# A change to a kernel

A Trainium2 kernel in raw Bass. Each change is traced through the code before it is run; then its result is given, and at the end why.

## The inputs

From the reference program:

~~~python
kernel_name = 'mk_flamingo_gated_d4_seqx_r8_73b3b2'
~~~

The reference program's inputs, by name, type and shape:

~~~text
x: float32 [8, 128, 512]
ctx_4096: float32 [8, 128, 512]
mask_Bx1x4096_ff1: float32 [8, 1, 512]
g_xattn: float32 [4]
g_ffn: float32 [4]
L0_xattn_Wq: float32 [64, 128]
L0_xattn_bq: float32 [64]
L0_xattn_Wk: float32 [64, 128]
L0_xattn_bk: float32 [64]
L0_xattn_Wv: float32 [64, 128]
L0_xattn_bv: float32 [64]
L0_xattn_Wo: float32 [128, 64]
L0_xattn_bo: float32 [128]
L0_ffn_w1: float32 [1376, 512]
L0_ffn_w2: float32 [1376, 512]
L0_ffn_w3: float32 [512, 1376]
L1_ffn_W_org: float32 [512, 512]
L1_ffn_lora_down: float32 [8, 512, 64]
L1_ffn_lora_up: float32 [8, 64, 512]
L1_ffn_lora_keys: float32 [8, 128]
L1_ffn_Wq: float32 [128, 512]
L2_xattn_Wq: float32 [1536, 512]
L2_xattn_Wk: float32 [384, 512]
L2_xattn_Wv: float32 [384, 512]
L2_xattn_Wo: float32 [512, 1536]
L2_ffn_W_base: float32 [512, 512]
L2_ffn_b_base: float32 [512]
L2_ffn_W_router: float32 [8, 512]
L2_ffn_A: float32 [8, 16, 512]
L2_ffn_B: float32 [8, 512, 16]
L3_xattn_wq: float32 [512, 512]
L3_xattn_wk: float32 [128, 512]
L3_xattn_wv: float32 [128, 512]
L3_xattn_wo: float32 [512, 512]
L3_xattn_ln_w: float32 [512]
L3_ffn_w_gate: float32 [1376, 512]
L3_ffn_w_up: float32 [1376, 512]
L3_ffn_w_down: float32 [512, 1376]
~~~

## The kernel

This version passes the check below. Parts that the changes do not touch are left out, as marked.

~~~python
from contextlib import ExitStack
import numpy as np
import concourse.bass as bass
from concourse import mybir
F32 = mybir.dt.float32
F16 = mybir.dt.float16
BF16 = mybir.dt.bfloat16
U32 = mybir.dt.uint32
ALU = mybir.AluOpType
ACT = mybir.ActivationFunctionType
AX = mybir.AxisListType
P = 128
NB = 8
D = 512
KT = D // P
EPS = 1e-5
def after(eng, sem, value):
    eng.wait_ge(sem, value)
    if not isinstance(value, int):
        eng.sem_inc(PASSED[str(eng.engine)], 1)
PASSED = {}
class Chip:
# ... lines 23 to 25 left out
        sb = self.sb
        self.x = sb("x_res", [P, NB, D])
        self.ctx_n = sb("ctx_nat", [P, NB, D])
        self.ctx_t = sb("ctx_tr", [P, KT, NB * P])
# ... lines 30 to 34 left out
        self.tanh_g = sb("tanh_g", [P, 8])
# ... lines 36 to 51 left out
    def sb(self, name, shape, dt=F32, ctx=None):
        return (ctx or self.ctx).enter_context(self.nc.sbuf_tensor(name, shape, dt))
    def sem(self, name, ctx=None):
        if ctx is None:
            return self.ctx.enter_context(self.nc.semaphore(name))
# ... lines 57 to 68 left out
    def x_at(self, b):
        return self.x[:, bass.ds(b, 1), :].rearrange("p a n -> p (a n)")
def row_stats(chip, dve, b, s_x, updates):
    after(dve, s_x, updates)
    chip.nc.vector.bn_stats(chip.ln_stats[:, bass.ds(b, 1), :], chip.x_at(b)).then_inc(chip.ln_sems["stats_ready"], 1)
def layernorm_all(chip, tag, transposed, loads=None, rms=False, prepare=None, scratch=None):
# ... lines 75 to 79 left out
    with ExitStack() as ctx:
        if transposed:
            hn = scratch if scratch is not None else chip.sb("ln_h" + tag, [P, 2, D], F32, ctx)
            ps = ctx.enter_context(nc.psum_tensor("ln_ps" + tag, [P, 2, D], F32))
# ... lines 84 to 170 left out
def load_inputs(chip):
    nc, a = chip.nc, chip.args
    with ExitStack() as ctx:
        ones = chip.sb("ones_f", [P, P], F32, ctx)
        with nc.Block() as block:
            @block.sync
            def _(sp):
# ... lines 178 to 180 left out
                sp.dma_start(chip.ctx_n[:, :, :], a["ctx"].rearrange("b p n -> p b n")).then_inc(chip.s_ctx, 16)
# ... lines 182 to 193 left out
            def _(act):
                act.wait_ge(chip.s_in, 16 * 3)
                nc.scalar.activation(chip.tanh_g[:], chip.gates[:], ACT.Tanh).then_inc(chip.s_tg, 1)
# ... lines 197 to 206 left out
def l0_attention(chip):
    nc, a = chip.nc, chip.args
    h_n = chip.hall[:, :].rearrange("p (b n) -> p b n", b=NB)
    with ExitStack() as ctx:
        sb = lambda n, s, d=F32: chip.sb("a0_" + n, s, d, ctx)
# ... lines 212 to 232 left out
        nmax = sb("neg_max", [P, P])
# ... lines 234 to 239 left out
        tmp = sb("tmp", [P, 2, D])
        s_w = sem("weights_landed")
        s_c = sem("consts_ready")
# ... lines 243 to 264 left out
        s_x = sem("x_updated")
# ... lines 266 to 270 left out
        with ExitStack() as pctx:
            ps = lambda n, s, d=F32: pctx.enter_context(nc.psum_tensor("a0_" + n, s, d))
# ... lines 273 to 277 left out
            with nc.Block() as block:
# ... lines 279 to 302 left out
                def _(pe):
# ... lines 304 to 306 left out
                    pe.sem_inc(s_raw, 2)
                    pe.sem_inc(s_qk, 2)
                    pe.sem_inc(s_or, 1)
                    pe.sem_inc(s_o, 1)
# ... lines 311 to 375 left out
                    def step(b, s, last=False):
                        n = b + 1
                        if not last:
                            proj(n, 0)
                            proj(n, 1)
                        scores_t(b, s, 0)
                        for k in range(H0):
                            if k + 1 < H0:
                                scores_t(b, s, k + 1)
                            pv(b, s, k)
                            if last:
                                continue
                            if k < 2:
                                proj(n, k + 2)
                            if k == 2:
                                v_proj(n)
                                scores(n, 1 - s, 0)
                            if k in (3, 5):
                                scores(n, 1 - s, k // 2 * 3 - 2)
                                scores(n, 1 - s, k // 2 * 3 - 1)
                            if k in (4, 6, 7):
                                scores(n, 1 - s, 3 if k == 4 else k)
                            if k == 7:
                                maxima_as_rows(n)
# ... lines 400 to 406 left out
                def _(act):
                    act.wait_ge(s_w, 16 * 7)
                    act.wait_ge(chip.s_ctx, 16 * (1 + KT))
                    def biased(b, g):
                        after(act, s_proj, b * 4 + (g + 1))
                        after(act, s_qk, b * 4 + (g + 1))
                        nc.scalar.activation(raw[:, g % 2, :], pproj[:, g % 2, :], ACT.Identity,
                                             bias=bqk[:, g:g + 1]).then_inc(s_raw, 1)
# ... lines 415 to 423 left out
                    def step(b, last=False):
                        if not last:
                            biased(b + 1, 0)
                            static_ctx(b + 1)
                            biased(b + 1, 1)
                        for k in range(H0):
                            exponentials(b, k)
                            if k in (1, 2) and not last:
                                biased(b + 1, k + 1)
                        after(act, s_pv, b * 8 + 8)
                        after(act, s_o, b + 1)
                        nc.scalar.copy(oraw[:, :], po[:, :]).then_inc(s_or, 1)
# ... lines 436 to 443 left out
                def _(dve):
# ... lines 445 to 448 left out
                    nc.vector.tensor_reduce(lo4, gv, AX.X, ALU.add).then_inc(s_c, 1)
# ... lines 450 to 455 left out
                    def second(b):
                        after(dve, s_or, b + 2)
                        nc.vector.reciprocal(rec[:, :], oraw[64:128, :]).then_inc(s_rec, 1)
# ... lines 459 to 461 left out
                    def first(b, s):
# ... lines 463 to 478 left out
                        for k in range(H0):
                            t, q = k // 4, k % 4
                            after(dve, s_sa, b * 8 + (k + 1))
                            nc.vector.tensor_reduce(nmax[:, 32 * q + 4 * t:32 * q + 4 * t + 4],
                                                    psa[:, k % 2, :].rearrange("p (n j) -> p n j", n=WN),
                                                    AX.X, ALU.max, negate=True).then_inc(s_max, 1)
# ... lines 485 to 494 left out
            with nc.Block() as block:
# ... lines 496 to 504 left out
                def _(pe):
                    pe.sem_inc(s_y, 2)
# ... lines 507 to 514 left out
                def _(dve):
                    dve.sem_inc(s_x, 2)
                    with dve.Fori(0, NB // 2) as pair:
                        for u in range(2):
# ... lines 519 to 524 left out
                            nc.vector.scalar_tensor_tensor(out=chip.x_at(b), in0=tmp[:, u, :],
                                                           scalar=chip.tanh_g[:, 0:1], in1=chip.x_at(b),
                                                           op0=ALU.mult, op1=ALU.add).then_inc(s_x, 1)
# ... lines 528 to 548 left out
def l0_ffn(chip):
# ... lines 550 to 562 left out
    with ExitStack() as ctx:
        sb = lambda n, s, d=F32: chip.sb("f0_" + n, s, d, ctx)
        sem = lambda n: chip.sem("f0_" + n, ctx)
        ps = lambda n, s, d=F32: ctx.enter_context(nc.psum_tensor("f0_" + n, s, d))
# ... lines 567 to 580 left out
        s_n = sem("normalized")
# ... lines 582 to 594 left out
        s_x = sem("x_updated")
# ... lines 596 to 613 left out
        with nc.Block() as block:
            @block.sync
            def _(sp):
                with sp.Fori(1, MT // 2) as i:
                    for u in range(2):
                        m = i * 2 + u
                        after(sp, s_sg, m * LEVELS - LEVELS)
                        sp.dma_start(wch[:, u, 0:D], w1[bass.ds(m * P, P), :]).then_inc(s_wl[u], 16)
                        sp.dma_start(wch[:, u, D:2 * D], w2[bass.ds(m * P, P), :]).then_inc(s_wl[u], 16)
                        sp.dma_start(wch[:, u, 2 * D:C], w3[:, bass.ds(m * D, D)]).then_inc(s_wl[u], 16)
# ... lines 624 to 629 left out
            def _(pe):
                pe.sem_inc(s_used, RING)
                pe.sem_inc(s_u, 2)
# ... lines 633 to 660 left out
                def step(m, u):
                    for k in range(LEVELS):
                        level(m + 1, k)
                        if k % 3 == 2:
                            gemm(m, u, k // 3)
                    for idx in (5, 6, 7):
                        gemm(m, u, idx)
                    transposed(m + 1, 0)
                    for idx in (8, 9, 10):
                        gemm(m, u, idx)
                    transposed(m + 1, 1)
                    for idx in range(11, 16):
                        gemm(m, u, idx)
# ... lines 674 to 688 left out
                step(0, 0)
                with pe.Fori(0, (MT - 3) // 2) as i:
                    for u in range(2):
                        step(i * 2 + (u + 1), 1 - u)
                step(MT - 2, 1)
# ... lines 694 to 698 left out
                for i in range(NB):
                    if i in (0, NB // 2):
                        pe.wait_ge(s_h, 2 * MT + 1 + i // (NB // 2))
                    if i >= 2:
                        pe.wait_ge(s_x, i - 1)
# ... lines 704 to 709 left out
            def _(act):
                act.sem_inc(s_sil, 2)
# ... lines 712 to 716 left out
                def w3_scaled(m, u):
                    after(act, s_used, m * LEVELS + (LEVELS + RING))
                    after(act, s_ams, m + 1)
                    for g in range((LAST3 if isinstance(m, int) and m == MT - 1 else D) // 64):
                        to = q3[:, bass.ds(m * D + 64 * g, 64)] if not isinstance(m, int) else \
# ... lines 722 to 732 left out
                def step(m, u):
                    silu(m, 0)
                    w3_scaled(m + 1, 1 - u)
                    stored(m + 1, 1 - u, 0)
                    stored(m + 1, 1 - u, 1)
                    silu(m, 1)
# ... lines 739 to 746 left out
                step(0, 0)
                with act.Fori(0, (MT - 3) // 2) as i:
                    for u in range(2):
                        step(i * 2 + (u + 1), 1 - u)
                step(MT - 2, 1)
# ... lines 752 to 757 left out
            def _(dve):
                dve.sem_inc(s_h, 2)
                def maxima(m, u, landed):
                    after(dve, s_wl[u], landed)
                    nc.vector.tensor_reduce(am[:, u, :], blocks(wch[:, u, :]), AX.X, ALU.max,
                                            apply_absolute_value=True).then_inc(s_am, 1)
                def normalized(m, u, first=False):
                    after(dve, s_am, m * 2 + 1)
                    nc.vector.tensor_scalar(rec[:, u, :], am[:, u, :], 1e-37, None, ALU.max).then_inc(s_am, 1)
                    after(dve, s_am, m * 2 + 2)
                    nc.vector.reciprocal(rec[:, u, :], rec[:, u, :]).then_inc(s_rec, 1)
                    if not first:
                        after(dve, s_q3, m - 1)
                    nc.vector.tensor_scalar(ams[:, u, :], am[:, u, :], CODE_UNIT, None, ALU.mult).then_inc(s_ams, 1)
                    after(dve, s_rec, m + 1)
                    nc.vector.tensor_tensor(blocks(wch[:, u, :]), blocks(wch[:, u, :]), per_block(rec[:, u, :], NBLK),
                                            ALU.mult).then_inc(s_n, 1)
# ... lines 775 to 788 left out
                def product(m, g):
# ... lines 790 to 792 left out
                    out = hid[0:r, m, g * D:(g + 1) * D] if isinstance(m, int) else \
                        hid[0:r, bass.ds(m, 1), g * D:(g + 1) * D].rearrange("p a n -> p (a n)")
                    nc.vector.tensor_tensor(out, pu[0:r, g, :], sil[0:r, g, :], ALU.mult).then_inc(s_h, 1)
                def step(m, u, landed, more=True):
                    sides(m + 1, 1 - u, range(0, 5))
                    if not (isinstance(m, int) and m == 0):
                        product(m - 1, 1)
                    sides(m + 1, 1 - u, range(5, LEVELS))
                    if more:
                        maxima(m + 2, u, landed)
                    scaled(m + 1, 1 - u)
                    if more:
                        normalized(m + 2, u)
                    product(m, 0)
                maxima(0, 0, 48)
                normalized(0, 0, first=True)
                sides(0, 0, range(LEVELS))
                maxima(1, 1, 48)
                scaled(0, 0, first=True)
                normalized(1, 1, first=True)
                step(0, 0, 96)
                with dve.Fori(0, (MT - 3) // 2) as i:
                    for u in range(2):
                        step(i * 2 + (u + 1), 1 - u, i * 48 + (96 + 48 * u))
                step(MT - 2, 1, None, more=False)
# ... lines 818 to 820 left out
                for b in range(NB):
                    dve.wait_ge(s_d, b + 1)
                    nc.vector.scalar_tensor_tensor(out=chip.x_at(b), in0=psum[:, b % 2, :], scalar=chip.tanh_g[:, 4:5],
                                                   in1=chip.x_at(b), op0=ALU.mult, op1=ALU.add).then_inc(s_x, 1)
                    row_stats(chip, dve, b, s_x, b + 1)
# ... lines 826 to 836 left out
def l2_attention_weights(chip):
    r = chip.regA
    q, kv = HEADS2 * HD2, KV2 * HD2
    o1 = KT * q
    o2, o3 = o1 + KT * kv, o1 + 2 * KT * kv
# ... lines 842 to 844 left out
            r[:, o3:o3 + q // P * D].rearrange("p (k o) -> p k o", k=q // P))
def l2_attention_loads(chip):
    wq, wk, wv, wo = l2_attention_weights(chip)
    a, landed, loads = chip.args, chip.s_l2a, []
    for k in range(KT):
        raw_k = a["l2_wk"][:, k, :].rearrange("p (r u d) -> p u r d", r=KV2, d=32)
        raw_q = a["l2_wq"][:, k, :].rearrange("p (r g u d) -> p u g r d", r=KV2, d=32, u=U2)
        for u in range(U2):
            loads.append((wk[:, k, u * P:(u + 1) * P].rearrange("p (r d) -> p r d", d=32), raw_k[:, u], landed))
            for g in range(HEADS2 // KV2):
                at = (u * (HEADS2 // KV2) + g) * P
                loads.append((wq[:, k, at:at + P].rearrange("p (r d) -> p r d", d=32), raw_q[:, u, g], landed))
    return loads + [(wv, a["l2_wv"], landed), (wo, a["l2_wo"], landed)]
U2 = HD2 // 32
L2_LOADS = KT * U2 * (1 + HEADS2 // KV2) + 2
H1, C1 = 8, 16
def l1_attention(chip):
    nc = chip.nc
    layernorm_all(chip, "a1", transposed=False, loads=l1_ffn_loads(chip) + l2_attention_loads(chip))
    h_n = chip.hall[:, :].rearrange("p (b n) -> p b n", b=NB)
    KW = P + H1
    with ExitStack() as ctx:
# ... lines 867 to 878 stand in the diff
        drec = sb("den_rec", [P, 2, KT, H1])
        tmp = sb("tmp", [P, 2, D])
        s_c = sem("const_ready")
        s_k = sem("head_columns_ready")
        s_nmx = sem("neg_max_ready")
        s_ek = sem("exp_k_ready")
        s_eq = sem("exp_q_ready")
        s_tr = sem("k_transposed")
        s_kt = sem("k_t_ready")
        s_krec = sem("k_rec_ready")
        s_kvp = sem("kv_product_ready")
        s_kv = sem("kv_ready")
        s_out = sem("out_ready")
        s_dr = sem("den_rec_ready")
        s_t = sem("tmp_ready")
        s_y = sem("y_ready")
        s_x = sem("x_updated")
        with nc.Block() as block:
            @block.gpsimd
            def _(pool):
                nc.gpsimd.memset(same[:], 1.0).then_inc(s_c, 1)
                v = same[:, :].rearrange("p (g e) -> p g e", g=H1)
                pool.wait_ge(s_c, 1)
                nc.gpsimd.affine_select(out=v, in_=v, compare_op=ALU.is_ge, fill=0.0, base=0,
                                        pattern=[[-C1, H1], [0, C1]], channel_multiplier=1).then_inc(s_c, 1)
                pool.wait_ge(s_c, 2)
                nc.gpsimd.affine_select(out=v, in_=v, compare_op=ALU.is_ge, fill=0.0, base=C1 - 1,
                                        pattern=[[C1, H1], [0, C1]], channel_multiplier=-1).then_inc(s_c, 1)
            @block.scalar
            def _(act):
                with act.Fori(0, NB // 2) as pair:
# ... lines 910 to 940 stand in the diff
                        after(pe, s_kv, b + 1)
                        for k in range(KT):
# ... lines 943 to 983 stand in the diff
                        nc.vector.reciprocal(drec[:, u, :, :], pout[:, u, :, P:KW]).then_inc(s_dr, 1)
                        after(dve, s_dr, b + 1)
                        nc.vector.tensor_tensor(tmp[:, u, :].rearrange("p (k g e) -> p k g e", k=KT, g=H1),
# ... lines 987 to 1002 stand in the diff
    layernorm_all(chip, "f1", transposed=True)
    h_t = chip.hall[:, :].rearrange("p (k t) -> p k t", k=KT)
    worg, down, up, wq, keys = l1_ffn_weights(chip)
    with ExitStack() as ctx:
        sb = lambda n, s, d=F32: chip.sb("f1_" + n, s, d, ctx)
        sem = lambda n: chip.sem("f1_" + n, ctx)
        ps = lambda n, s, d=F32: ctx.enter_context(nc.psum_tensor("f1_" + n, s, d))
        psc, phl, pout = ps("ps_score", [P, 2, D]), ps("ps_hl", [P, 2, D]), ps("ps_out", [P, 2, D])
        ones = sb("ones", [P, P])
        hs = sb("h_b", [P, 2, KT, P])
        hm = sb("h_sum", [P, 2, KT])
        qb = sb("q_bcast", [P, 2, P])
        nmx = sb("neg_max", [P, 2, 1])
        e8 = sb("exp", [P, 2, E1])
        es = sb("exp_sum", [P, 2, 1])
        er = sb("exp_rec", [P, 2, 1])
        cc = sb("coeff", [P, 2, KT])
        hl = sb("hl", [P, 2, KT, P])
        s_c = sem("const_ready")
        s_hs = sem("h_b_ready")
        s_hm = sem("h_sum_ready")
# ... lines 1024 to 1033 left out
        s_x = sem("x_updated")
        with nc.Block() as block:
            @block.gpsimd
            def _(pool):
                nc.gpsimd.memset(ones[:], 1.0).then_inc(s_c, 1)
                with pool.Fori(0, NB // 2) as pair:
                    for u in range(2):
                        b = pair * 2 + u
                        after(pool, s_y, b + 1)
                        nc.gpsimd.tensor_copy(hs[:, u, :, :], h_t[:, :, bass.ds(b * P, P)]).then_inc(s_hs, 1)
            @block.tensor
            def _(pe):
                pe.wait_ge(chip.s_l1f, 16 * 5)
                pe.sem_inc(s_y, 2)
                with pe.Fori(0, NB // 2) as pair:
# ... lines 1049 to 1065 left out
                    for u in range(2):
                        b = pair * 2 + u
                        after(pe, s_x, b + 1)
                        for k in range(KT):
                            nc.tensor.matmul(pout[:, u, :], hs[:, u, k, :], worg[:, k, :], start=(k == 0), stop=False)
                        after(pe, s_hl, b + 1)
                        for t in range(KT):
                            mm = nc.tensor.matmul(pout[:, u, :], hl[:, u, t, :], up[:, t, :], start=False,
# ... lines 1074 to 1076 left out
            def _(act):
                with act.Fori(0, NB // 2) as pair:
                    for u in range(2):
                        b = pair * 2 + u
                        after(act, s_nmx, b + 1)
                        nc.scalar.activation(e8[:, u, :], psc[:, u, 0:E1], ACT.Exp, bias=nmx[:, u, :],
                                             accum_out=es[:, u, :]).then_inc(s_e, 1)
            @block.vector
            def _(dve):
                dve.sem_inc(s_x, 2)
                dve.wait_ge(s_c, 1)
                with dve.Fori(0, NB // 2) as pair:
                    for u in range(2):
                        b = pair * 2 + u
                        after(dve, s_hs, b + 1)
                        nc.vector.tensor_reduce(hm[:, u, :], hs[:, u, :, :], AX.X, ALU.add).then_inc(s_hm, 1)
# ... lines 1093 to 1098 left out
                    for u in range(2):
                        b = pair * 2 + u
                        after(dve, s_sc, b + 1)
                        nc.vector.tensor_reduce(nmx[:, u, :], psc[:, u, 0:E1], AX.X, ALU.max, negate=True)\
                          .then_inc(s_nmx, 1)
                    for u in range(2):
                        b = pair * 2 + u
                        after(dve, s_e, b + 1)
                        nc.vector.reciprocal(er[:, u, :], es[:, u, :]).then_inc(s_er, 1)
# ... lines 1108 to 1117 left out
                    for u in range(2):
                        b = pair * 2 + u
                        after(dve, s_y, b + 3)
                        nc.vector.scalar_tensor_tensor(out=chip.x_at(b), in0=pout[:, u, :], scalar=chip.tanh_g[:, 5:6],
                                                       in1=chip.x_at(b), op0=ALU.mult, op1=ALU.add).then_inc(s_x, 1)
                        row_stats(chip, dve, b, s_x, b + 3)
def l2_attention(chip):
# ... lines 1125 to 1130 left out
    U = HD2 // 32
    with ExitStack() as ctx:
        sb = lambda n, s, d=F32: chip.sb("a2_" + n, s, d, ctx)
# ... lines 1134 to 1139 left out
        kt = sb("k_t", [P, U, 2 * P])
# ... lines 1141 to 1143 left out
        nmax = sb("neg_max", [P, P])
# ... lines 1145 to 1150 left out
        s_c = sem("const_ready")
# ... lines 1152 to 1172 left out
        s_x = sem("x_updated")
# ... lines 1174 to 1179 left out
        ps = lambda n, s, d=F32: ctx.enter_context(nc.psum_tensor("a2_ps_" + n, s, d))
        pst, pb, po, py = ps("st", [P, KV2, D]), ps("b", [P, 2, D]), ps("o", [P, D]), ps("y", [P, D])
# ... lines 1182 to 1184 left out
        with nc.Block() as block:
            @block.tensor
            def _(pe):
                pe.wait_ge(chip.s_l2a, 16 * L2_LOADS)
                pe.wait_ge(s_c, 3)
                def queries(b, u, free=None):
                    if free:
                        after(pe, *free)
                    for g in range(G2):
                        for k in range(KT):
                            mm = nc.tensor.matmul(pb[:, u % 2, g * P:(g + 1) * P], wq_of(k, u, g),
                                                  h_t[:, k, bass.ds(b * P, P)], start=(k == 0), stop=(k == KT - 1))
                    mm.then_inc(s_qp, 1)
                def keys(b, u, free=None):
                    if free:
                        after(pe, *free)
                    for part, src in ((0, chip.ctx_t), (1, h_t)):
                        for k in range(KT):
                            mm = nc.tensor.matmul(pb[:, 1 - u % 2, part * P:(part + 1) * P], wk_of(k, u),
                                                  src[:, k, bass.ds(b * P, P)], start=(k == 0), stop=(k == KT - 1))
                    mm.then_inc(s_kp, 1)
                def values(b, part, free=None):
# ... lines 1207 to 1209 left out
                    for k in range(KT):
                        mm = nc.tensor.matmul(py[:, 0:KV2 * HD2], (cs, hs)[part][:, k, :], wv[:, k, :],
# ... lines 1212 to 1325 left out
            def _(act):
                def static_copies(b):
                    nc.scalar.copy(cs[:], chip.ctx_t[:, :, bass.ds(b * P, P)]).then_inc(s_cs, 1)
                    nc.scalar.copy(hs[:], h_t[:, :, bass.ds(b * P, P)]).then_inc(s_cs, 1)
# ... lines 1330 to 1332 left out
                def keys(b, u):
                    after(act, s_kp, b * 3 + (u + 1))
                    nc.scalar.copy(kt[:, u, :], pb[:, 1 - u % 2, 0:2 * P]).then_inc(s_kt, 1)
# ... lines 1336 to 1374 left out
            def _(dve):
# ... lines 1376 to 1379 left out
                def updated(b):
                    after(dve, s_y, b + 1)
                    nc.vector.scalar_tensor_tensor(out=chip.x_at(b), in0=py[:, :], scalar=chip.tanh_g[:, 2:3],
                                                   in1=chip.x_at(b), op0=ALU.mult, op1=ALU.add).then_inc(s_x, 1)
                    row_stats(chip, dve, b, s_x, b + 1)
# ... lines 1385 to 1387 left out
                def keys16(b, u):
                    after(dve, s_kt, b * 3 + (u + 1))
                    nc.vector.tensor_copy(k16[:, u, :], kt[:, u, :]).then_inc(s_16, 1)
                def values(b, part):
                    after(dve, s_vp, b * 2 + (part + 1))
                    nc.vector.tensor_copy(v[:, part, :, 0:HD2],
                                          py[:, 0:KV2 * HD2].rearrange("p (g e) -> p g e", g=KV2)).then_inc(s_v, 1)
                def maxima(b, pair):
                    after(dve, s_sa, b * 2 + (pair + 1))
                    for half in range(2):
                        to = nmax[:, :].rearrange("p (r x) -> p r x", r=KV2)[:, 2 * half:2 * half + 2,
                                                                             2 * pair:2 * pair + 2]
                        nc.vector.tensor_reduce(to, pst[:, 2 * half:2 * half + 2, :]
                                                .rearrange("p r (e s) -> p r e s", e=2), AX.X, ALU.max, negate=True)\
                          .then_inc(s_max, 1)
# ... lines 1403 to 1408 left out
                def normalized(b, r):
                    after(dve, s_pv, b * 4 + (r + 1))
                    og = po[:, 0:G2 * (HD2 + 1)].rearrange("p (g e) -> p g e", g=G2)
                    nc.vector.reciprocal(rec[:, r % 2, :], og[:, :, HD2]).then_inc(s_rec, 1)
                    after(dve, s_rec, b * 4 + (r + 1))
                    nc.vector.tensor_tensor(o[:, r * G2 * HD2:(r + 1) * G2 * HD2].rearrange("p (g e) -> p g e", g=G2),
                                            og[:, :, 0:HD2], rec[:, r % 2, :].rearrange("p (g a) -> p g a", a=1)
                                            .broadcast_to([P, G2, HD2]), ALU.mult).then_inc(s_o, 1)
# ... lines 1417 to 1455 left out
def l2_ffn(chip):
# ... lines 1457 to 1459 left out
    wra, wbase, wb, bias = l2_ffn_weights(chip)
    with ExitStack() as ctx:
        sb = lambda n, s, d=F32: chip.sb("f2_" + n, s, d, ctx)
        sem = lambda n: chip.sem("f2_" + n, ctx)
        ps = lambda n, s, d=F32: ctx.enter_context(nc.psum_tensor("f2_ps_" + n, s, d))
        pr, ptr, pout = ps("ra", [P, 2, D]), ps("tr", [P, 2, D]), ps("out", [P, 2, D])
# ... lines 1466 to 1470 left out
        nmx = sb("neg_max", [P, 2, 1])
# ... lines 1472 to 1481 left out
        s_c = sem("const_ready")
# ... lines 1483 to 1488 left out
        s_tr = sem("weighted_transposed")
        s_hwt = sem("weighted_t_ready")
        s_y = sem("y_ready")
        s_x = sem("x_updated")
        with nc.Block() as block:
            @block.gpsimd
            def _(pool):
# ... lines 1496 to 1498 left out
                with pool.Fori(0, NB // 2) as pair:
                    for u in range(2):
                        b = pair * 2 + u
                        after(pool, s_y, b + 1)
                        nc.gpsimd.tensor_copy(hs[:, u, :, :], h_t[:, :, bass.ds(b * P, P)]).then_inc(s_hs, 1)
                l3_queries_laid_out(chip, pool)
            @block.tensor
            def _(pe):
                pe.wait_ge(chip.s_l2f, 16 * 4)
                pe.wait_ge(s_c, 3)
                pe.sem_inc(s_y, 2)
                with pe.Fori(0, NB // 2) as pair:
# ... lines 1511 to 1517 left out
                    for u in range(2):
# ... lines 1519 to 1524 left out
                        nc.tensor.transpose(ptr[:, u, 0:P], hw[:, u, :], chip.ident[:]).then_inc(s_tr, 1)
                        after(pe, s_hwt, b + 1)
                        nc.tensor.matmul(pout[:, u, :], hwt[:, u, :], wb, start=False, stop=True).then_inc(s_y, 1)
            @block.scalar
            def _(act):
                with act.Fori(0, NB // 2) as pair:
                    for u in range(2):
                        b = pair * 2 + u
                        after(act, s_nmx, b + 1)
                        nc.scalar.activation(e8[:, u, :], pr[:, u, 0:E2], ACT.Exp, bias=nmx[:, u, :]).then_inc(s_e, 1)
                    for u in range(2):
                        b = pair * 2 + u
                        after(act, s_tr, b + 1)
                        nc.scalar.copy(hwt[:, u, :], ptr[:, u, 0:P]).then_inc(s_hwt, 1)
            @block.vector
            def _(dve):
                dve.sem_inc(s_x, 2)
# ... lines 1542 to 1545 left out
                with dve.Fori(0, NB // 2) as pair:
# ... lines 1547 to 1551 left out
                    for u in range(2):
# ... lines 1553 to 1560 left out
                        nc.vector.reciprocal(tr[:, u, :], ts[:, u, :]).then_inc(s_ch, 1)
# ... lines 1562 to 1576 left out
                    for u in range(2):
                        b = pair * 2 + u
                        after(dve, s_y, b + 3)
                        nc.vector.scalar_tensor_tensor(out=chip.x_at(b), in0=pout[:, u, :], scalar=chip.tanh_g[:, 6:7],
                                                       in1=chip.x_at(b), op0=ALU.mult, op1=ALU.add).then_inc(s_x, 1)
# ... lines 1582 to 1683 left out
def l3_attention(chip):
# ... lines 1685 to 1692 left out
    with ExitStack() as ctx:
        sb = lambda n, s, d=F32: chip.sb("a3_" + n, s, d, ctx)
# ... lines 1695 to 1706 left out
        nmax = sb("neg_max", [P, P])
# ... lines 1708 to 1723 left out
        s_tr = sem("weights_transposed")
        s_ws = sem("weights_stored")
        s_wm = sem("w_down_middle_stored")
        s_c = sem("const_ready")
        s_k = sem("masks_ready")
# ... lines 1729 to 1746 left out
        s_x = sem("x_updated")
# ... lines 1748 to 1755 left out
        ps = lambda n, s, d=F32: ctx.enter_context(nc.psum_tensor("a3_ps_" + n, s, d))
        pa, pst = ps("a", [P, 2, D]), ps("st", [P, 2, D])
        po, pden = ps("o", [P, D]), ps("den", [P, D])
        pm, py = ps("mix", [P, D]), ps("y", [P, D])
        pk, pv_, pn = pm[:, 0:2 * P], pm[:, 2 * P:3 * P], pm[:, 3 * P:4 * P]
        with nc.Block() as block:
            @block.sync
            def _(sp):
                gu, down = chip.args["l3_wgu"], chip.args["l3_wd"]
                with sp.Fori(0, NB) as j:
                    for p, (at, r) in enumerate(GU):
                        after(sp, s_q, j * 4 + (p + 1))
                        sp.dma_start(raw[p][0:r, :], gu[bass.ds(j * STEP_ROWS + at, r), :]).then_inc(s_wl[p], 16)
                    after(sp, s_q, j * 4 + 4)
                    for half in range(2):
                        sp.dma_start(raw[3][WDR * half:WDR * half + WDR, :],
                                     down[bass.ds(j * WDR, WDR), WDO * half:WDO * half + WDC]).then_inc(s_wl[3], 16)
            @block.tensor
            def _(pe):
                pe.wait_ge(s_c, 5)
                pe.sem_inc(s_tr, 4)
                pe.wait_ge(s_k, 5)
                pe.sem_inc(s_pv, 1)
                pe.sem_inc(s_kv, 1)
# ... lines 1780 to 1851 left out
                def weights_transposed(j, f):
# ... lines 1853 to 1871 left out
                    mm.then_inc(s_tr, 1)
                def step(b, s, before=True, last=False):
                    n = b + 1
                    scores_t(b, s, 0)
                    if not last:
                        queries(n, range(0, 4))
                    scores_t(b, s, 1)
                    if not last:
                        queries(n, range(4, 8))
                    scores_t(b, s, 2)
                    if not last:
                        keys_and_values(n)
                    scores_t(b, s, 3)
                    if before:
                        weights_transposed(b - 1, 0)
                    scores_t(b, s, 4)
                    if before:
                        weights_transposed(b - 1, 1)
                    if not last:
                        scores(n, 1 - s, 0)
                    scores_t(b, s, 5)
                    if before:
                        weights_transposed(b - 1, 2)
                    if not last:
                        scores(n, 1 - s, 1)
                    scores_t(b, s, 6)
                    if before:
                        weights_transposed(b - 1, 3)
                    scores_t(b, s, 7)
                    if not last:
                        scores(n, 1 - s, 2)
                    if before:
                        output(b - 1)
                    weighted_values(b, s, 0)
                    weighted_values(b, s, 1)
                    if not last:
                        scores(n, 1 - s, 3)
                        maxima_as_rows(n)
# ... lines 1910 to 1920 left out
                pe.wait_ge(s_x, NB + 1)
# ... lines 1922 to 1924 left out
            def _(act):
                def context(b):
                    after(act, s_kv, b + 1)
                    nc.scalar.copy(cs[:], chip.ctx_t[:, :, bass.ds(b * P, P)]).then_inc(s_cs, 1)
# ... lines 1929 to 1957 left out
                def step(b, s, before=True, last=False):
                    if not last:
                        context(b + 1)
                    exponentials(b, 0)
                    exponentials(b, 1)
                    if not last:
                        queries(b + 1, 1 - s)
                    exponentials(b, 2)
                    if not last:
                        keys(b + 1)
                    exponentials(b, 3)
                    if before:
                        weights_stored(b - 1, 0)
                    exponentials(b, 4)
                    if before:
                        weights_stored(b - 1, 1)
                    exponentials(b, 5)
                    if before:
                        weights_stored(b - 1, 2)
                    exponentials(b, 6)
                    if before:
                        weights_stored(b - 1, 3)
                    exponentials(b, 7)
# ... lines 1981 to 1992 left out
            def _(dve):
                dve.sem_inc(s_o, 1)
                dve.sem_inc(s_k4, 1)
                dve.sem_inc(s_x, 1)
                id_ = chip.ident[:, :]
                nc.vector.tensor_reduce(head4[:], id_.rearrange("p (b i) -> p i b", i=QG), AX.X, ALU.add)\
                  .then_inc(s_k, 1)
                for c in range(NC):
                    nc.vector.tensor_reduce(sel2c[:, c:c + 1],
                                            id_.rearrange("p (r c i) -> p c r i", r=RG, c=8)[:, c], AX.XY, ALU.add)\
                      .then_inc(s_k, 1)
                nc.vector.tensor_reduce(lowk[:, 0:1], id_.rearrange("p (r h y) -> p h r y", r=RG, h=2)[:, 1], AX.XY,
                                        ALU.add, negate=True).then_inc(s_k, 1)
                dve.wait_ge(s_k, 4)
                nc.vector.tensor_copy(sel2[:, :, :], sel2c[:, :].rearrange("p (c a) -> p c a", a=1)
                                      .broadcast_to([P, NC, P])).then_inc(s_k, 1)
                def updated(b):
                    after(dve, s_y, b + 1)
                    nc.vector.scalar_tensor_tensor(out=chip.x_at(b), in0=py[:, :], scalar=chip.tanh_g[:, 3:4],
                                                   in1=chip.x_at(b), op0=ALU.mult, op1=ALU.add).then_inc(s_x, 1)
                    row_stats(chip, dve, b, s_x, b + 2)
# ... lines 2014 to 2036 left out
                def maxima(b, unit):
                    c, pair = unit // 2, unit % 2
                    after(dve, s_sa, b * 4 + (unit + 1))
                    to = nmax[:, :].rearrange("p (r x) -> p r x", r=RG)[:, 2 * pair:2 * pair + 2, QG * c:QG * c + QG]
                    nc.vector.tensor_reduce(to, pa[:, :, :].rearrange("p e (i j) -> p e i j", i=QG), AX.X, ALU.max,
                                            negate=True).then_inc(s_max, 1)
# ... lines 2043 to 2053 left out
                def step(b, s, before=True):
                    j, n = b, b + 1
                    rounding(j, 0, 0)
                    rounding(j, 0, 1)
                    rounding(j, 0, 2)
                    front(n, 1 - s)
                    rounding(j, 0, 3)
                    rounding(j, 1, 0)
                    maxima(n, 0)
                    rounding(j, 1, 1)
                    rounding(j, 1, 2)
                    maxima(n, 1)
                    rounding(j, 1, 3)
                    rounding(j, 2, 0)
                    maxima(n, 2)
                    rounding(j, 2, 1)
                    rounding(j, 2, 2)
                    if before:
                        updated(b - 1)
                    maxima(n, 3)
                    rounding(j, 2, 3)
                    maxima_spread(n)
                    back(b)
                    for part in range(4):
                        rounding(j, 3, part)
# ... lines 2079 to 2095 left out
def l3_ffn(chip):
# ... lines 2097 to 2101 left out
    with ExitStack() as ctx:
        sb = lambda n, s, d=F32: chip.sb("f3_" + n, s, d, ctx)
        sem = lambda n: chip.sem("f3_" + n, ctx)
        ps = lambda n, s, d=F32: ctx.enter_context(nc.psum_tensor("f3_ps_" + n, s, d))
# ... lines 2106 to 2114 left out
        ptr = ps("tr", [P, 2, 2 * D], BF16)
# ... lines 2116 to 2127 left out
        s_x = sem("x_updated")
        with nc.Block() as block:
# ... lines 2130 to 2216 left out
            def _(dve):
# ... lines 2218 to 2229 left out
                def updated(b):
                    after(dve, s_y, b + 1)
                    nc.vector.scalar_tensor_tensor(out=chip.x_at(b), in0=pd[:, :], scalar=chip.tanh_g[:, 7:8],
                                                   in1=chip.x_at(b), op0=ALU.mult, op1=ALU.add).then_inc(s_x, 1)
# ... lines 2234 to 2267 left out
        chip = Chip(nc, ctx, args, out)
# ... lines 2269 to 2322 left out
~~~

## The check

Each version is built for the chip and then run in the instruction-level simulator with its race detector on. The run must end, and the outputs must be finite and agree with the reference within bounds. A version can fail by a data race, a semaphore race, a deadlock, NaN or inf, wrong values, a read of memory that it has not written, or a refusal by the build. The simulator fills memory that was never written with NaN and refuses most reads of bytes that still belong to an earlier tile.

## Change 1, to the kernel above

~~~diff
--- before.py
+++ after.py
@@ -867,12 +867,13 @@
         sb = lambda n, s, d=F32: chip.sb("a1_" + n, s, d, ctx)
         sem = lambda n: chip.sem("a1_" + n, ctx)
         ps = lambda n, s, d=F32: ctx.enter_context(nc.psum_tensor("a1_" + n, s, d))
-        ptr, pkv, pout = ps("ps_tr", [P, 2, D]), ps("ps_kv", [P, 2, D]), ps("ps_out", [P, 2, KT, D // 2])
+        ptr, pout = ps("ps_tr", [P, 2, D]), ps("ps_out", [P, 2, KT, D // 2])
+        pkv, py = ps("ps_kv", [P, 4, P]), ps("ps_y", [P, D])
         same = sb("same_head", [P, P])
-        nmx = sb("neg_max", [P, 2, 1])
+        nmx = sb("neg_max", [P, NB])
         ek = sb("exp_k", [P, 2, D])
-        ksum = sb("k_sum", [P, 2, 1])
-        krec = sb("k_rec", [P, 2, 1])
+        ksum = sb("k_sum", [P, NB])
+        krec = sb("k_rec", [P, NB])
         eq = sb("exp_q", [P, 2, D])
         kt = sb("k_t", [P, 2, KT, P])
         kv = sb("kv", [P, 2, KW])
@@ -910,31 +911,36 @@
                     for u in range(2):
                         b = pair * 2 + u
                         after(act, s_nmx, b + 1)
+                        after(act, s_tr, b + 1)
+                        nc.scalar.activation(ek[:, u, :], chip.ctx_n[:, bass.ds(b, 1), :].rearrange("p a n -> p (a n)"),
+                                             ACT.Exp, bias=nmx[:, bass.ds(b, 1)], accum_out=ksum[:, bass.ds(b, 1)])\
+                          .then_inc(s_ek, 1)
+                    for u in range(2):
+                        b = pair * 2 + u
                         after(act, s_out, b + 1)
-                        nc.scalar.activation(ek[:, u, :], chip.ctx_n[:, bass.ds(b, 1), :].rearrange("p a n -> p (a n)"),
-                                             ACT.Exp, bias=nmx[:, u, :], accum_out=ksum[:, u, :]).then_inc(s_ek, 1)
                         nc.scalar.activation(eq[:, u, :], h_n[:, bass.ds(b, 1), :].rearrange("p a n -> p (a n)"),
                                              ACT.Exp).then_inc(s_eq, 1)
             @block.tensor
             def _(pe):
                 pe.wait_ge(s_c, 3)
+                pe.sem_inc(s_tr, 2)
                 pe.sem_inc(s_out, 2)
-                with pe.Fori(0, NB // 2) as pair:
-                    for u in range(2):
-                        b = pair * 2 + u
-                        after(pe, s_ek, b + 1)
-                        after(pe, s_x, b + 1)
+                def keys_transposed(pair):
+                    for u in range(2):
+                        after(pe, s_ek, pair * 2 + (u + 1))
                         for k in range(KT):
                             mm = nc.tensor.transpose(ptr[:, u, k * P:(k + 1) * P], ek[:, u, k * P:(k + 1) * P],
                                                      chip.ident[:])
                         mm.then_inc(s_tr, 1)
+                def key_values(pair):
                     for u in range(2):
                         b = pair * 2 + u
                         after(pe, s_kt, b + 1)
                         for k in range(KT):
-                            mm = nc.tensor.matmul(pkv[:, u, 0:P], kt[:, u, k, :], chip.ctx_t[:, k, bass.ds(b * P, P)],
+                            mm = nc.tensor.matmul(pkv[:, u, :], kt[:, u, k, :], chip.ctx_t[:, k, bass.ds(b * P, P)],
                                                   start=(k == 0), stop=(k == KT - 1))
                         mm.then_inc(s_kvp, 1)
+                def outputs(pair):
                     for u in range(2):
                         b = pair * 2 + u
                         after(pe, s_eq, b + 1)
@@ -943,41 +949,47 @@
                             mm = nc.tensor.matmul(pout[:, u, k, 0:KW], eq[:, u, k * P:(k + 1) * P], kv[:, u, :],
                                                   start=True, stop=True)
                         mm.then_inc(s_out, 1)
+                def transposed_back(pair):
                     for u in range(2):
                         b = pair * 2 + u
                         after(pe, s_t, b + 1)
+                        after(pe, s_x, b + 1)
                         for k in range(KT):
-                            mm = nc.tensor.transpose(ptr[:, u, k * P:(k + 1) * P], tmp[:, u, k * P:(k + 1) * P],
+                            mm = nc.tensor.transpose(py[:, k * P:(k + 1) * P], tmp[:, u, k * P:(k + 1) * P],
                                                      chip.ident[:])
                         mm.then_inc(s_y, 1)
+                keys_transposed(0)
+                with pe.Fori(0, NB // 2 - 1) as pair:
+                    key_values(pair)
+                    keys_transposed(pair + 1)
+                    outputs(pair)
+                    transposed_back(pair)
+                key_values(NB // 2 - 1)
+                outputs(NB // 2 - 1)
+                transposed_back(NB // 2 - 1)
             @block.vector
             def _(dve):
-                dve.sem_inc(s_x, 2)
-                dve.wait_ge(s_c, 3)
-                for u in range(2):
-                    nc.vector.tensor_copy(kv[:, u, P:KW], same[:, :].rearrange("p (g e) -> p g e", g=H1)[:, :, 0])\
-                      .then_inc(s_k, 1)
-                dve.wait_ge(s_k, 2)
+                dve.sem_inc(s_x, 1)
                 def maxima(pair):
                     for u in range(2):
-                        nc.vector.tensor_reduce(nmx[:, u, :], chip.ctx_n[:, bass.ds(pair * 2 + u, 1), :], AX.X, ALU.max,
+                        b = pair * 2 + u
+                        nc.vector.tensor_reduce(nmx[:, bass.ds(b, 1)], chip.ctx_n[:, bass.ds(b, 1), :], AX.X, ALU.max,
                                                 negate=True).then_inc(s_nmx, 1)
-                def attend(pair, more=True):
-                    for u in range(2):
-                        b = pair * 2 + u
-                        after(dve, s_tr, b + 1)
+                def keys_stored(pair):
+                    for u in range(2):
+                        after(dve, s_tr, pair * 2 + (u + 3))
                         nc.vector.tensor_copy(kt[:, u, :, :], ptr[:, u, :].rearrange("p (k c) -> p k c", k=KT))\
                           .then_inc(s_kt, 1)
+                def key_values(pair):
                     for u in range(2):
                         b = pair * 2 + u
                         after(dve, s_ek, b + 1)
-                        nc.vector.reciprocal(krec[:, u, :], ksum[:, u, :]).then_inc(s_krec, 1)
+                        nc.vector.reciprocal(krec[:, bass.ds(b, 1)], ksum[:, bass.ds(b, 1)]).then_inc(s_krec, 1)
                         after(dve, s_krec, b + 1)
-                        after(dve, s_kvp, b + 1)
-                        nc.vector.scalar_tensor_tensor(out=kv[:, u, 0:P], in0=pkv[:, u, 0:P], scalar=krec[:, u, :],
+                        after(dve, s_kvp, pair * 2 + 2)
+                        nc.vector.scalar_tensor_tensor(out=kv[:, u, 0:P], in0=pkv[:, u, :], scalar=krec[:, bass.ds(b, 1)],
                                                        in1=same[:, :], op0=ALU.mult, op1=ALU.mult).then_inc(s_kv, 1)
-                    if more:
-                        maxima(pair + 1)
+                def normalized(pair):
                     for u in range(2):
                         b = pair * 2 + u
                         after(dve, s_out, b + 3)
@@ -987,16 +999,33 @@
                                                 pout[:, u, :, 0:P].rearrange("p k (g e) -> p k g e", g=H1),
                                                 drec[:, u, :, :].rearrange("p k (g a) -> p k g a", a=1)
                                                 .broadcast_to([P, KT, H1, C1]), ALU.mult).then_inc(s_t, 1)
+                def updated(pair):
                     for u in range(2):
                         b = pair * 2 + u
                         after(dve, s_y, b + 1)
-                        nc.vector.scalar_tensor_tensor(out=chip.x_at(b), in0=ptr[:, u, :], scalar=chip.tanh_g[:, 1:2],
+                        nc.vector.scalar_tensor_tensor(out=chip.x_at(b), in0=py[:, :], scalar=chip.tanh_g[:, 1:2],
                                                        in1=chip.x_at(b), op0=ALU.mult, op1=ALU.add).then_inc(s_x, 1)
-                        row_stats(chip, dve, b, s_x, b + 3)
+                        row_stats(chip, dve, b, s_x, b + 2)
+                def step(pair, further, more=True):
+                    key_values(pair)
+                    if further:
+                        maxima(pair + 2)
+                    if more:
+                        keys_stored(pair + 1)
+                    normalized(pair)
+                    updated(pair)
                 maxima(0)
-                with dve.Fori(0, NB // 2 - 1) as pair:
-                    attend(pair)
-                attend(NB // 2 - 1, more=False)
+                maxima(1)
+                dve.wait_ge(s_c, 3)
+                for u in range(2):
+                    nc.vector.tensor_copy(kv[:, u, P:KW], same[:, :].rearrange("p (g e) -> p g e", g=H1)[:, :, 0])\
+                      .then_inc(s_k, 1)
+                dve.wait_ge(s_k, 2)
+                keys_stored(0)
+                with dve.Fori(0, NB // 2 - 2) as pair:
+                    step(pair, further=True)
+                step(NB // 2 - 2, further=False)
+                step(NB // 2 - 1, further=False, more=False)
 E1, R1 = 8, 64
 def l1_ffn(chip):
     nc = chip.nc
~~~

### Trace

1. The hunks in order.
 - Allocation: `pkv` shrinks from [P,2,D] to [P,4,P], and a new `py` [P,D] appears. `nmx`, `ksum` and `krec` become [P,NB].
 - Scalar engine: `ek` gets its own loop with a new wait on `s_tr`, and `eq` keeps the `s_out` wait in a second loop.
 - Tensor engine: the body is split into four functions, `s_tr` gets a preset of 2, and the next pair's key transposes move ahead of `outputs`. Back-transposes go to `py` with a wait on `s_x`.
 - Vector engine: the `s_x` preset falls from 2 to 1, and `attend` is split. Maxima run two pairs ahead, key copies run one pair ahead, `s_kvp` is waited for per pair, and row statistics wait at b+2.

2. PSUM space. `ptr` is 2·512·4 = 4096 B, 2 banks. `pout` is 2·4·256·4 = 8192 B, 4 banks. `pkv` is 4·128·4 = 2048 B, 1 bank. `py` is 2048 B, 1 bank. The total is 8 banks, exactly the PSUM size. Every size is a whole number of banks, so no tensor straddles one badly. SBUF grows by 3·24 B per partition of payload, which is small.

3. Do the two halves of `pkv` in one bank harm each other? For each u the matmuls use `start=(k == 0)`. The Trainium skill's PSUM page says the first matmul of a group clears written-bits over the whole bank, but not data. The u=0 group has finished its four matmuls before u=1 starts, so no open sum is lost, and u=1 covers its own columns. The finished u=0 data stays.

4. Does the vector engine read `pkv[:, 0, :]` while the tensor engine writes `pkv[:, 1, :]` in the same bank? The new wait is `after(dve, s_kvp, pair * 2 + 2)` for both u. For pair 0 that is 2, met only after both groups. For pair 3 it is 8, the last group. The next write to the bank is `key_values(pair + 1)`, behind `outputs(pair)`, which waits `s_kv, b + 1` for both b. Both reads have therefore completed. The shared bank is safe.

5. `s_tr` counts. The preset is 2, and each key block adds 1; back-transposes add to `s_y` only. `ek` for b waits b+1: b=0 waits 1, b=1 waits 2, both met by the preset. b=2 waits 3, so transpose 0 is done and `ek[:,0]` is free. b=7 waits 8, six transposes, so block 5 is done. `keys_stored` waits pair·2+u+3: for pair 0, 3 and 4; for pair 3, 9 and 10, which are all eight blocks plus the preset. The counts agree. The preset and the later increments come from one queue, the preset first.

6. Is `ptr` overwritten before it is copied? `keys_transposed(pair+1)` stands behind `key_values(pair)`, whose `after(pe, s_kt, b + 1)` needs both copies of that pair. Within a pair, u=0 and u=1 are separate banks, so copying u=0 beside the transposing of u=1 does not collide. Back-transposes no longer touch `ptr`.

7. Is `kt` overwritten while matmuls read it? `keys_stored(pair+1)` follows the vector engine's `key_values(pair)`, which waited for `s_kvp` ≥ 2·pair+2, so both groups had finished reading. `keys_stored(0)` has no predecessor.

8. `py` is a single bank used by every b. The preset of `s_x` is 1, and the transpose of b waits b+1. b=0 waits 1, preset alone; b=1 waits 2, so update 0 has read `py`; b=7 waits 8, update 6 done. The update of b waits `s_y` ≥ b+1, which is the transposes of b. Row statistics at b+2 require the preset plus b+1 updates, which is the update of b itself. The change from b+3 matches the smaller preset.

9. `kv`, `tmp`, `pout` and `eq`. The `kv` write for pair+1 follows `normalized(pair)`, which waited `s_out` ≥ b+3 for both b, so the output matmuls have read `kv`. The `tmp` write for pair+1 follows `updated(pair)`, which waited on `s_y`. `outputs(pair+1)` writes `pout` after `transposed_back(pair)` waited on `s_t`, behind the reads of `pout`. `eq` is rewritten after `s_out` ≥ b+1, with preset 2, which is outputs through b−2. All four reuses have a wait.

10. The small columns. `nmx[:, b]` is written once by the vector engine and read by the scalar engine after `s_nmx` ≥ b+1. `ksum[:, b]` is written by the accumulating `ek` activation and read after `s_ek` ≥ b+1. `krec[:, b]` is written by the reciprocal and read after `s_krec` ≥ b+1, which the vector page requires for a per-partition scalar on the same engine. No column is reused. The operands are fp32 [P,1] in SBUF, legal for a bias, an accumulator and a scalar, now at a register-held offset. The Trainium skill does not refuse that for aligned addresses; the printed lines do not show the builder's handling of a dynamic scalar.

11. Vector trips. Maxima 0 and 1 come first, then loop pairs 0 and 1 run maxima 2 and 3, so all four are done. Copies: 0 before the loop, 1 and 2 in it, 3 in `step(2)`. `step(3)` copies none. Tensor trips 0 to 2 transpose pairs 1 to 3, and the tail does pair 3. Every pair is produced and consumed once.

12. Could the new order cycle? In trip 0 the tensor engine waits for `ek` of pair 1 before `outputs(0)`. The scalar engine reaches it after `eq` 0 and 1, whose `s_out` waits of 1 and 2 are met by the preset. `s_nmx` 3 and 4 come from the prelude, and `s_tr` 3 and 4 from pair 0. In trip 2, `ek` of pair 3 needs `s_nmx` 8, from `step(1)`, and `eq` of pair 2 needs `s_out` 6, that is four outputs, done in trip 1. The vector engine's `keys_stored(pair+1)` needs only transposes that precede `outputs(pair)`. No cycle forms.

13. The moved `dve.wait_ge(s_c, 3)` now follows the two early maxima, which read only `ctx_n` and write `nmx`. Both reads of `same` by the vector engine, the copies and the `key_values` product, come after it, and `s_k` ≥ 2 precedes any `s_kv` increment. `kv[:, u, P:KW]` is therefore written before a matmul reads it.

14. No fault was met. The riskiest access is the shared `pkv` bank, closed by `after(dve, s_kvp, pair * 2 + 2)` and by the `s_kv` waits in `outputs`. The remaining doubt is the dynamic scalar, bias and accumulator operands at build. The forecast is a pass.

Verdict before the run: it passes the check (chance of passing: 88 in 100).

### Result

The version passed the check. It also gave the right result on a Trainium2 chip.

## Why change 1 passed

A near version failed with a data race:

~~~text
PsumBankConflict: PSUM bank conflict (core 0): DVE READ(a1_ps_kv) and the earlier PE WRITE(a1_ps_kv) both use PSUM bank 6, partitions 0-31, and nothing orders them: the earlier instruction is PE instruction #2363 and engine DVE is only synchronized with PE instructions through #2359.
Prior Instruction I-3978 :  PE Matmult out=[dt.float32@a1_ps_kv_set+128:[[512, 128], [1, 128]]] in=[dt.float32@ctx_tr_set:R[PE_tmp_3976][[4096, 128], [1, 128]], dt.float32@a1_k_t_set+896:[[1024, 128], [1, 128]]] start_tensor_calc=False stop_tensor_calc=True tile_size=(128, 128) tile_position=(0, 0)  update:S[a1_kv_product_ready]++1
[cut]
~~~

From that version to this one:

~~~diff
--- before.py
+++ after.py
@@ -987,5 +987,5 @@
                         nc.vector.reciprocal(krec[:, bass.ds(b, 1)], ksum[:, bass.ds(b, 1)]).then_inc(s_krec, 1)
                         after(dve, s_krec, b + 1)
-                        after(dve, s_kvp, b + 1)
+                        after(dve, s_kvp, pair * 2 + 2)
                         nc.vector.scalar_tensor_tensor(out=kv[:, u, 0:P], in0=pkv[:, u, :], scalar=krec[:, bass.ds(b, 1)],
                                                        in1=same[:, :], op0=ALU.mult, op1=ALU.mult).then_inc(s_kv, 1)
~~~

The change packs both `pkv` halves into one PSUM bank: [P, 4, P] in fp32 is 4·128·4 = 2048 B per partition, where [P, 2, D] gave each half its own bank. The tensor engine fills u=0 and u=1 back to back, so a vector read of `pkv[:, 0, :]` could meet the writes of `pkv[:, 1, :]`. The columns differ, but the Trainium skill's PSUM page says engines must be kept apart by bank and quadrant, not by address.

The line that keeps it right is `after(dve, s_kvp, pair * 2 + 2)`. For pair 0 both reads wait for 2, so both groups have finished. Refilling the bank is held by `after(pe, s_kv, b + 1)` in `outputs(pair)`, which precedes the next `key_values`.

The near version had `after(dve, s_kvp, b + 1)`, so u=0 of pair 0 waited for 1 only. Its message names a DVE read of `a1_ps_kv` and a PE write at `a1_ps_kv_set+128`, the u=1 half, both in bank 6, with DVE synchronized through #2359 and the write at #2363. The difference of four likely is the four matmuls of u=1. The old wait was enough while each half had a whole bank.

The trace in hindsight. The forecast was right. Step 4 decided it: it asked about exactly the bank sharing that the near version's message reports, and closed it with the right line and counts of 2 and 8. The recounts agree: 8 banks in step 2, `s_tr` from 3 to 10 in step 5, `s_x` from 1 to 8 in step 8. The result settles the doubt in steps 10 and 14 about a register-held offset for the bias, accumulator and scalar columns: the build accepted them, and the chip gave the right result. Step 2 left the SBUF total open, with growth of 72 B per partition; the build settles that too.

To carry over. When two PSUM halves that had a bank each are packed into one bank, check that a reader of one half waits for the writes of both, or that the writes of the other half wait for that reader, since the PSUM page's rule goes by bank and quadrant and not by address.
